# A change to a kernel

A Trainium2 kernel in Tile for eight cores. Each change is traced through the code before it is run; then its result is given, and at the end why.

## The inputs

From the reference program:

~~~python
kernel_name = 'mk_vit_tower_d1_tok_img512_r4_93eed6'
~~~

The reference program's inputs, by name, type and shape, before any split over the cores:

~~~text
x: bfloat16 [16, 3, 96, 96]
L0_tok_w: bfloat16 [128, 768]
L0_tok_b: bfloat16 [128]
L0_attn_w_q_u: bfloat16 [128, 512]
L0_attn_w_k_u: bfloat16 [128, 512]
L0_attn_w_v_u: bfloat16 [128, 512]
L0_attn_w_q_c: bfloat16 [128, 512]
L0_attn_w_k_c: bfloat16 [128, 512]
L0_attn_w_v_c: bfloat16 [128, 512]
L0_attn_w_out: bfloat16 [512, 128]
L0_ffn_Wg: bfloat16 [128, 8]
L0_ffn_W1: bfloat16 [8, 128, 512]
L0_ffn_b1: bfloat16 [8, 512]
L0_ffn_W2: bfloat16 [8, 512, 128]
L0_ffn_b2: bfloat16 [8, 128]
~~~

## The kernel

This version passes the check below.

~~~python
import concourse.bass as bass
from concourse import mybir
BF = mybir.dt.bfloat16
F32 = mybir.dt.float32
U32 = mybir.dt.uint32
ACT = mybir.ActivationFunctionType
ALU = mybir.AluOpType
AX = mybir.AxisListType
NEG = -1.0e30
EPS = 1e-5
EPS_A = 1.0013580322265625e-05
EPS_B = -1.3562384992837906e-08
EPS_HI = 0.0179443359375
EPS_LO = -5.5789947509765625e-05
def input_shard_spec():
    return {"x": (("core_a", "core_b", "hbm"), None, None, None)}
def kernel(tc, ins, outs):
    nc = tc.nc
    with (
        tc.sbuf_pool(name="sb", bufs=1) as sb,
        tc.psum_pool(name="ps", bufs=1) as ps,
        tc.manual_schedule(),
    ):
        _body(tc, nc, ins, outs, sb, ps)
def _body(tc, nc, ins, outs, sb, ps):
    x = ins["x"]
    out = outs[0]
    PE, DVE, AC, PL, SP = nc.tensor, nc.vector, nc.scalar, nc.gpsimd, nc.sync
    def f2(t):
        return t.rearrange("p a b -> p (a b)")
    def S(name, shape, dt=BF):
        return sb.tile(shape, dt, name=name)
    def P(name, shape, bank, dt=F32):
        return ps.tile(shape, dt, name=name, offset=bank * 2048)
    def mm(o, l, r, start, stop):
        PE.matmul(o, l, r, start=start, stop=stop, skip_group_check=True)
    w_sb = S("w_sb", [128, 2048])
    x_sb = S("x_sb", [128, 24, 96])
    wT = S("wT", [128, 16, 130])
    SP.dma_start(out=w_sb[:, 0:768], in_=ins["L0_tok_w"][:, :])
    xv = x[:, :, :, :].rearrange("b c (hp ph) w -> ph (b c hp) w", ph=16)
    ones1 = S("ones1", [128, 128])
    def fill_x(e, p0, p1, g, v):
        e.memset(x_sb[p0:p1, g:g + 6].rearrange("p a b -> p (a b)").bitcast(U32), v)
    PL.memset(ones1[:], 1.0)
    fill_x(DVE, 32, 64, 18, 0x3F803F80)
    fill_x(DVE, 32, 64, 0, 0x3F803F80)
    DVE.memset(w_sb[:, 768:1016], 0.0)
    fill_x(PL, 64, 128, 18, 0)
    fill_x(DVE, 64, 128, 0, 0)
    DVE.memset(w_sb[:, 1784:2048], 0.0)
    DVE.memset(wT[:, 7:16].rearrange("p a b -> p (a b)").bitcast(U32), 0)
    def load_x(e, c, g0, g1):
        e.dma_start(out=x_sb[16 * c:16 * c + 16, g0:g1, :], in_=xv[:, 6 * c + g0:6 * c + g1, :])
    load_x(AC, 0, 0, 24)
    load_x(SP, 2, 0, 6)
    load_x(SP, 1, 0, 24)
    load_x(PL, 2, 18, 24)
    PL.dma_start(out=w_sb[:, 768:769], in_=ins["L0_tok_b"][:].unsqueeze(1))
    AC.preload_act_table_set("natural_log_exp_and_others")
    wts = {}
    for nme in ["k_u", "q_u", "v_u", "q_c", "k_c", "w_out", "v_c"]:
        if nme == "w_out":
            wo = S("wo", [128, 4, 128])
            SP.dma_start(out=wo[:], in_=ins["L0_attn_w_out"][:, :].rearrange("(c p) e -> p c e", p=128))
            continue
        wts[nme] = S("w" + nme, [128, 512])
        SP.dma_start(out=wts[nme][:], in_=ins["L0_attn_w_" + nme][:, :])
    w1 = S("w1", [128, 8, 512])
    w2 = S("w2", [128, 32, 128])
    w1v = ins["L0_ffn_W1"][:, :, :].rearrange("e d f -> d e f")
    w2v = ins["L0_ffn_W2"][:, :, :].rearrange("e (fb f) d -> f (e fb) d", f=128)
    for i in (0, 4):
        SP.dma_start(out=w1[:, i:i + 4], in_=w1v[:, i:i + 4])
    for i in (0, 16):
        SP.dma_start(out=w2[:, i:i + 16], in_=w2v[:, i:i + 16])
    ident = S("ident", [128, 128])
    cmat = S("cmat", [128, 129])
    mq = S("mq", [128, 128])
    nid = S("nid", [128, 128])
    onesm = S("onesm", [128, 128])
    zero1 = S("zero1", [128, 1])
    maskc = S("maskc", [128, 4, 36])
    masks = S("masks", [128, 4, 36])
    maska = S("maska", [128, 36])
    maskr = S("maskr", [128, 36])
    a_t = S("a_t", [128, 8, 64])
    vuT = S("vuT", [128, 4, 2, 64])
    p_bds = [S(f"p_bd{i}", [128, 4, 72]) for i in range(2)]
    vT = S("vT", [128, 4, 2, 64])
    sq = S("sq", [128, 2, 64])
    b1t = S("b1t", [128, 128])
    b2t = S("b2t", [128, 128])
    two72 = S("two72", [128, 72])
    epsv = S("epsv", [128, 73])
    wg = S("wg", [128, 8])
    mhalf = S("mhalf", [72, 1], F32)
    PL.memset(mhalf[:], -0.5)
    DVE.memset(zero1[:], 0.0)
    DVE.memset(cmat[:, 128:129], 1.0 / 128)
    DVE.memset(onesm[:], 1.0 / 128)
    DVE.memset(sq[:], 0.0)
    PL.affine_select(
        out=ident[:], in_=ones1[:], pattern=[[-1, 128]], compare_op=ALU.is_equal,
        fill=0.0, base=0, channel_multiplier=1,
    )
    PL.memset(b1t[:], 0.0)
    PL.dma_start(out=wg[:], in_=ins["L0_ffn_Wg"][:, :])
    PL.dma_start(out=b1t[0:32, :], in_=ins["L0_ffn_b1"][:, :].rearrange("e (fb f) -> (e fb) f", f=128))
    mrs = S("mrs", [128, 72])
    epsr = S("epsr", [128, 1])
    DVE.memset(mrs[:], 0.0)
    DVE.memset(epsr[:], 0.0)
    DVE.memset(epsr[0:1], EPS_HI)
    DVE.memset(epsr[32:33], EPS_LO)
    DVE.tensor_scalar(cmat[:, 0:128], ident[:], 1.0 / 128, None, ALU.subtract)
    for im in range(2):
        sl = slice(64 * im, 64 * im + 64)
        PL.affine_select(
            out=masks[sl], in_=zero1[sl].unsqueeze(1).broadcast_to([64, 4, 36]),
            pattern=[[0, 4], [-1, 36]], compare_op=ALU.is_gt, fill=NEG, base=0, channel_multiplier=1,
        )
    for im in range(2):
        sl = slice(64 * im, 64 * im + 64)
        PL.affine_select(
            out=maska[sl], in_=ones1[sl, 0:36], pattern=[[1, 36]], compare_op=ALU.is_ge,
            fill=0.0, base=0, channel_multiplier=-1,
        )
    for im in range(2):
        sl = slice(64 * im, 64 * im + 64)
        PL.affine_select(
            out=maskc[sl], in_=zero1[sl].unsqueeze(1).broadcast_to([64, 4, 36]),
            pattern=[[0, 4], [-1, 36]], compare_op=ALU.is_ge, fill=NEG, base=0, channel_multiplier=1,
        )
    PL.memset(b2t[:], 0.0)
    for t in p_bds:
        PL.memset(t[:], 0.0)
    PL.memset(two72[:], 2.0)
    ndum = [0]
    def warm(n, bank):
        dm = P(f"dm{ndum[0]}", [128, 128], bank)
        ndum[0] += 1
        for _ in range(n):
            mm(dm[:], ones1[:], ones1[:], True, True)
    warm(21, 7)
    DVE.tensor_copy(w_sb[:, 1016:1784], w_sb[:, 0:768])
    DVE.memset(epsv[:], 0.0)
    DVE.memset(epsv[0:1], EPS_A)
    DVE.memset(epsv[32:33], EPS_B)
    DVE.memset(vuT[:], 0.0)
    def wv(q, n):
        return w_sb[:, q:q + 16 * n - 15:16]
    e0, e1 = AC.copy, DVE.tensor_copy
    pw = P("pwS", [64, 2, 129], 0)
    mm(pw[0:63, 0, :], wv(7, 63), cmat[:], True, True)
    mm(pw[0:63, 1, :], wv(15, 63), cmat[:], True, True)
    e0(wT[0:63, 7:16:8, 0:129], pw[0:63])
    xh = x_sb[:].rearrange("p (a b) (c q) -> p a (b c) q", b=6, q=16)
    for g, (a, b, ev) in enumerate([(1, 3, e0), (3, 5, e0), (5, 7, e1), (0, 1, e0)]):
        qs = range(a, b)
        n = len(qs)
        pw = P(f"pwT{g}", [128, 2, 129], g + 1)
        for j, q in enumerate(qs):
            mm(pw[:, j, :], wv(q, 128), cmat[:], True, True)
        ev(wT[:, a:b, 0:129], pw[:, 0:n])
        if g == 0:
            DVE.tensor_copy(xh[64:112, 0:4:3, :, 0:8], xh[0:48, 0:4:3, :, 8:16])
    warm(1, 7)
    qord = [7, 15, 1, 2, 3, 4, 0, 5, 6]
    x4 = x_sb[:, :, :].rearrange("p h (wp q) -> p q (h wp)", q=16)
    hT = P("hT", [128, 72], 6)
    def xs(q):
        return x4[0:128, q].rearrange("p (b t) -> p b t", t=36)[:, 0:4:3]
    for i, q in enumerate(qord):
        mm(hT[:].rearrange("p (b t) -> p b t", b=2), wT[0:128, q, 0:128], xs(q), i == 0, i == 8)
    hc = S("hc", [128, 72])
    sqv = sq[:, :, 0:36]
    AC.copy(hc[:], hT[:])
    AC.activation(sqv, hT[:].rearrange("p (a b) -> p a b", a=2), ACT.Square)
    hlo = S("hlo", [128, 72])
    DVE.memset(a_t[:], 0.0)
    DVE.memset(vT[:], 0.0)
    DVE.tensor_scalar(mq[:], ident[:], -0.25, None, ALU.mult)
    DVE.tensor_scalar(nid[:], ident[:], -1.0, None, ALU.mult)
    DVE.tensor_tensor(hlo[:], hT[:], hc[:], ALU.subtract)
    wgm = P("wgm", [128, 152], 3)
    mrp = wgm[0:1, 8:80]
    def mrow(i0, i1):
        for i in range(i0, i1):
            q = qord[i]
            mm(mrp.rearrange("p (b t) -> p b t", b=2), wT[0:128, q, 128:129], xs(q), i == 0, i == 8)
    pj = {}
    part = {"k_u": P("pk0", [128, 72], 7)[:], "v_u": wgm[:, 80:152]}
    def proj(nme, bank):
        pt = P("p" + nme, [128, 4, 72], bank)
        for blk in range(4):
            o = part[nme][:] if blk == 0 and nme in part else pt[:, blk, :]
            mm(o, wts[nme][:, 128 * blk:128 * blk + 128], hc[:], True, True)
        pj[nme] = pt
    varp = P("varp", [128, 73], 4)
    for q in qord[0:4]:
        mm(varp[0:1, 0:72].rearrange("p (b t) -> p b t", b=2), wT[0:128, q, 128:129], xs(q), True, True)
    proj("k_u", 0)
    mm(varp[:], ones1[:], epsv[:], True, False)
    mm(varp[:, 0:72], onesm[:], sqv, False, True)
    mm(varp[:, 72:73], sq[:].rearrange("p a b -> p (a b)"), onesm[:, 0:1], False, True)
    proj("v_u", 1)
    proj("q_c", 5)
    proj("q_u", 2)
    lnv = S("lnv", [128, 73], F32)
    rst = S("rst", [128, 73], F32)
    qk = {n: S("s" + n, [128, 4, 72]) for n in ["k_u", "q_u", "q_c", "k_c"]}
    AC.activation(qk["k_u"][:, 0], part["k_u"][:], ACT.Copy, scale=1.0 / 16)
    AC.activation(lnv[:], varp[:], ACT.Ln)
    AC.copy(vuT[:, 0, :, 0:36], part["v_u"][:].rearrange("p (b c) -> p b c", b=2))
    AC.activation(rst[:], lnv[:], ACT.Exp, scale=-0.5)
    rcol = rst[:, 72:73]
    rb = rst[:, 0:72].unsqueeze(1).broadcast_to([128, 4, 72])
    DVE.tensor_scalar(qk["k_u"][:, 1:4], pj["k_u"][:, 1:4], 1.0 / 16, None, ALU.mult)
    DVE.tensor_copy(vuT[:, 1:4, :, 0:36], pj["v_u"][:, 1:4].rearrange("p a (b c) -> p a b c", b=2))
    DVE.tensor_tensor(qk["q_c"][:], pj["q_c"][:], rb, ALU.mult)
    DVE.tensor_tensor(qk["q_u"][:], pj["q_u"][:], rb, ALU.mult)
    wgc = S("wgc", [128, 9])
    DVE.memset(wgc[:, 8:9], 0.0)
    wgp = wgm[:, 0:8]
    mrow(0, 9)
    mm(wgp, cmat[:, 0:128], wg[:], True, True)
    AC.preload_act_table_set("exp_and_others")
    PL.tensor_scalar(maskr[:], maska[:], rcol, None, ALU.mult)
    womn = S("womn", [128, 4])
    wt = wo
    n = 128
    while n > 32:
        n //= 2
        nx = S(f"wt{n}", [128, 4, n], F32)
        PL.tensor_tensor(nx[:], wt[:, :, 0:n], wt[:, :, n:2 * n], ALU.add)
        wt = nx
    PL.dma_start(out=b2t[0:8, :], in_=ins["L0_ffn_b2"][:, :])
    def scores(p, hp, lname, rname, start):
        for hh in range(4):
            for im in range(2):
                mm(
                    p[64 * im:64 * im + 36, 36 * hh:36 * hh + 36],
                    qk[lname][64 * hp:64 * hp + 64, hh, 36 * im:36 * im + 36],
                    qk[rname][64 * hp:64 * hp + 64, hh, 36 * im:36 * im + 36],
                    start, True,
                )
    sg = P("sg", [128, 2, 512], 0)
    for hp in range(2):
        mm(sg[:, hp, 0:144], ident[:], f2(masks[:]), True, False)
    aps = []
    for hp, bank in ((0, 5), (1, 4)):
        a = P(f"ap{hp}", [128, 144], bank)
        for hh in range(4):
            for im in range(2):
                mm(
                    a[64 * im:64 * im + 64, 36 * hh:36 * hh + 36],
                    vuT[64 * hp:64 * hp + 64, hh, im],
                    qk["q_c"][64 * hp:64 * hp + 64, hh, 36 * im:36 * im + 36],
                    True, True,
                )
        aps.append(a)
    for hp in range(2):
        scores(sg[:, hp, :], hp, "k_u", "q_u", False)
    proj("k_c", 6)
    proj("v_c", 2)
    scp = [P(f"sc{hp}", [128, 144], (7, 0)[hp]) for hp in range(2)]
    def cmask(hp):
        for im in range(2):
            sl = slice(64 * hp, 64 * hp + 64)
            mm(scp[hp][64 * im:64 * im + 64], ident[sl, sl], f2(maskc[sl]), True, False)
    th = S("th", [128, 2, 4, 36])
    for hp in range(2):
        AC.activation(f2(th[:, hp]), sg[:, hp, 0:144], ACT.Tanh, scale=rcol)
    for hp in range(2):
        DVE.tensor_tensor(
            a_t[:, 4 * hp:4 * hp + 4, 0:36],
            aps[hp][:].rearrange("p (b c) -> p b c", b=4),
            maskr[:].unsqueeze(1).broadcast_to([128, 4, 36]),
            ALU.mult,
        )
    DVE.tensor_copy(wgc[:, 0:8], wgp)
    wos = S("wos", [128, 4], F32)
    DVE.tensor_tensor(qk["k_c"][:], pj["k_c"][:], rb, ALU.mult)
    DVE.tensor_reduce(wos[:], wt[:], AX.X, ALU.add)
    DVE.tensor_scalar(womn[:], wos[:], -1.0 / 128, None, ALU.mult)
    sus = []
    for hp, bank in ((0, 5), (1, 4)):
        su = P(f"su{hp}", [128, 4, 36], bank)
        sus.append(su)
    def s_u(hp, rhs, start):
        for hh in range(4):
            for im in range(2):
                sl = slice(64 * im, 64 * im + 64)
                mm(sus[hp][sl, hh, :], a_t[sl, 4 * hp + hh, :], rhs(sl, hh), start and hh == 0, not start)
    for hp in range(2):
        s_u(hp, lambda sl, hh: ones1[sl, 0:36], True)
        if hp:
            cmask(0)
        s_u(hp, lambda sl, hh: th[sl, hp, hh, :], False)
    cmask(1)
    for hp in range(2):
        scores(scp[hp], hp, "q_c", "k_c", False)
    t2 = S("t2", [128, 2, 144], F32)
    pv = pj["v_c"][:].rearrange("p a (b c) -> p a b c", b=2)
    AC.copy(vT[:, 0:2, :, 0:36], pv[:, 0:2])
    for hp in range(2):
        AC.activation(t2[:, hp], f2(sus[hp][:]), ACT.Tanh, scale=1.0 / 32)
    AC.copy(vT[:, 2:4, :, 0:36], pv[:, 2:4])
    AC.copy(mrs[0:1], mrp)
    vws = [S(f"vw{i}", [128, 4, 128]) for i in range(2)]
    def vhead(hp, hh):
        return vT[64 * hp:64 * hp + 64, hh].rearrange("p a b -> p (a b)")
    vwp0a = P("vwp0a", [128, 2, 128], 1)
    vwp1a = P("vwp1a", [128, 2, 128], 6)
    vwpt = [[vwp0a], [vwp1a]]
    def vwp(h0, h1):
        for mean in (False, True):
            for hh in range(h0, h1):
                for hp in range(2):
                    sl = slice(64 * hp, 64 * hp + 64)
                    o = vwpt[hp][hh // 2][:, hh % 2, :]
                    r = womn[sl, hh:hh + 1].broadcast_to([64, 128]) if mean else wo[sl, hh, :]
                    mm(o, vhead(hp, hh), r, not mean and hh % 2 == 0, mean)
    vwp(0, 2)
    AC.activation(vws[0][:, 0:2], vwp0a[:], ACT.Copy, scale=rcol)
    wotp = P("wotp", [128, 4, 128], 2)
    woT = S("woT", [128, 4, 128])
    def wo_t(h0, h1):
        for hh in range(h0, h1):
            mm(wotp[:, hh, :] if hh < 3 else gwp[:, 64:192], wo[:, hh, :], ident[:], True, True)
    u = S("u", [128, 2, 144])
    for hp in range(2):
        DVE.scalar_tensor_tensor(u[:, hp], t2[:, hp], 1.0, f2(sus[hp][:]), ALU.add, ALU.mult)
    gw = S("gw", [128, 68])
    b1c = gw[:, 0:32]
    wog = gw[:, 32:68].rearrange("p (e h) -> p h e", h=4)
    gwp = P("gwp", [128, 192], 4)
    for hp in range(2):
        mm(scp[hp][:], mq[:], u[:, hp], False, False)
        wo_t(*((0, 3), (3, 4))[hp])
    AC.copy(woT[:, 0:3], wotp[:, 0:3])
    m = S("m", [128, 2, 4])
    zv = [t[:].rearrange("p (h k) -> p h k", k=36) for t in scp]
    for hp in range(2):
        DVE.tensor_reduce(m[:, hp], zv[hp], AX.X, ALU.max)
    def sub_max(hp):
        mm(zv[hp], nid[:], m[:, hp].unsqueeze(2).broadcast_to([128, 4, 36]), False, True)
    DVE.tensor_scalar(gw[:, 64:68], wos[:], 1.0 / 128, None, ALU.mult)
    DVE.tensor_copy(woT[:, 3], gwp[:, 64:192])
    for hp in range(2):
        sub_max(hp)
    gwv = gwp[:, 32:64].rearrange("p (e h) -> p h e", h=4)
    vwp0b = P("vwp0b", [128, 2, 128], 1)
    vwp1b = P("vwp1b", [128, 2, 128], 5)
    vwpt[0].append(vwp0b)
    vwpt[1].append(vwp1b)
    vwp(2, 4)
    mm(gwp[:, 0:32], b1t[:], ident[:, 0:32], True, True)
    for hh in range(4):
        mm(gwv[:, hh, :], woT[:, hh, :], wgc[:, 0:8], True, True)
    vgpt = [P(f"vgp{hp}", [128, 36], (6, 2)[hp]) for hp in range(2)]
    vgps = [t[:, 0:36].rearrange("p (h e) -> p h e", e=9) for t in vgpt]
    vwg = S("vwg", [128, 8, 9])
    pe = S("pe", [128, 2, 36, 4])
    sm = S("sm", [128, 2, 4], F32)
    rs = S("rs", [128, 2, 4])
    pn = S("pn", [128, 2, 36, 4])
    for hp in range(2):
        AC.activation(pe[:, hp].rearrange("p k h -> p h k"), zv[hp], ACT.Exp, scale=0.125)
    AC.activation(vws[1][:, 0:2], vwp1a[:], ACT.Copy, scale=rcol)
    AC.copy(gw[:, 0:64], gwp[:, 0:64])
    accb = P("acc", [72, 384], 7)
    acc = accb[:, 0:129]
    def fill(n):
        for _ in range(n):
            mm(accb[:, 256:384], two72[:], ones1[:], False, False)
    mm(acc[:, 128:129], two72[:], epsr[:], True, True)
    mm(accb[:, 256:384], two72[:], ones1[:], True, False)
    mm(acc[:, 0:128], hc[:], ident[:], True, False)
    mm(acc[:, 0:128], hlo[:], ident[:], False, False)
    AC.activation(vws[1][:, 2:4], vwp1b[:], ACT.Copy, scale=rcol)
    AC.activation(vws[0][:, 2:4], vwp0b[:], ACT.Copy, scale=rcol)
    for hp in range(2):
        DVE.tensor_reduce(sm[:, hp], pe[:, hp].rearrange("p k h -> p h k"), AX.X, ALU.add)
    for hp in range(2):
        with nc.allow_low_precision(reason="softmax weights are rounded to bf16 next"):
            DVE.reciprocal(rs[:, hp], sm[:, hp])
    for hp in range(2):
        DVE.tensor_tensor(pn[:, hp], pe[:, hp], rs[:, hp].unsqueeze(1).broadcast_to([128, 36, 4]), ALU.mult)
    for _ in range(2):
        mm(accb[0:64, 256:384], two72[:, 0:64], ones1[:], False, False)
    for hp in range(2):
        p_bd = p_bds[hp]
        ptps = [P(f"ptp{hp}{im}", [128, 4, 36], ((4, 3), (5, 0))[hp][im]) for im in range(2)]
        for im in range(2):
            for hh in range(4):
                mm(ptps[im][64 * im:64 * im + 36, hh, :], pn[:, hp, :, hh],
                   ident[:, 64 * im:64 * im + 36], True, True)
        for h0 in (0, 2):
            DVE.tensor_copy(p_bd[0:36, h0:h0 + 2, 0:36], ptps[0][0:36, h0:h0 + 2])
            AC.copy(p_bd[64:100, h0:h0 + 2, 36:72], ptps[1][64:100, h0:h0 + 2])
    for hp in range(2):
        for hh in range(4):
            mm(vgps[hp][:, hh, :], vhead(hp, hh), wog[64 * hp:64 * hp + 64, hh, :], True, True)
    for hp in range(2):
        DVE.tensor_scalar(vwg[:, 4 * hp:4 * hp + 4], vgps[hp], rcol, None, ALU.mult)
    lg = P("lg", [72, 9], 1)
    mm(lg[:], hc[:], wgc[:], True, False)
    mm(lg[:, 8:9], mrs[:], ones1[:, 0:1], False, False)
    for h in range(8):
        mm(acc[:, 0:128], p_bds[h // 4][:, h % 4, :], vws[h // 4][:, h % 4, :], False, h == 7)
    for h in range(8):
        mm(lg[:], p_bds[h // 4][:, h % 4, :], vwg[:, h, :], False, h == 7)
    groups = [(1, 1, 3), (2, 2, 3), (4, 3, 3), (1, 1, 3), (2, 2, 3), (4, 2, 2), (6, 1, 1)]
    b0s = [sum(nb * per for _, nb, per in groups[:i]) for i in range(len(groups))]
    fps = {}
    def region(gi):
        bank, nb, per = groups[gi]
        fps[gi] = P(f"f{gi}", [128, nb, 512], bank)
    def bias(gi, ks=None):
        bank, nb, per = groups[gi]
        if ks is None:
            region(gi)
        for k in ks or range(nb):
            s0 = b0s[gi] + k * per
            mm(fps[gi][:, k, 0:144 * per], b1t[:], ident[:, s0:s0 + per].unsqueeze(2).broadcast_to([128, per, 144]), True, False)
    def lay_bias(gi, ks=None):
        bank, nb, per = groups[gi]
        region(gi)
        for k in ks or range(nb):
            s0 = b0s[gi] + k * per
            DVE.tensor_copy(
                fps[gi][:, k, 0:144 * per].rearrange("p (a b) -> p a b", a=per),
                b1c[:, s0:s0 + per].unsqueeze(2).broadcast_to([128, per, 144]),
            )
    ss = S("ss", [72, 1], F32)
    sq2 = S("sq2", [72, 129])
    rs2 = S("rs2", [72, 1], F32)
    h2s = S("h2s", [72, 128])
    mx8 = S("mx8", [72, 8], F32)
    df = S("df", [72, 1], F32)
    idf = S("idf", [72, 72])
    dgt = S("dgt", [72, 72])
    hsr = S("hsr", [72, 128])
    hsn = S("hsn", [72, 128])
    xT = S("xT", [128, 2, 72])
    AC.activation(sq2[:], acc, ACT.Square, scale=128 ** -0.5, accum_out=ss[:])
    PL.tensor_tensor(rs2[:], ss[:], mhalf[:], ALU.pow)
    for gi in (1, 2):
        bias(gi)
    AC.copy(h2s[:], acc[:, 0:128])
    DVE.max(mx8[:], lg[:, 0:8])
    DVE.tensor_tensor(df[:], mx8[:, 0:1], mx8[:, 1:2], ALU.subtract)
    mcol = S("mcol", [72, 1], F32)
    DVE.tensor_copy(mcol[:], lg[:, 8:9])
    DVE.tensor_scalar(idf[:], ident[0:72, 0:72], df[:], 0.5, ALU.mult, ALU.mult)
    AC.activation(dgt[:], idf[:], ACT.Tanh, scale=rs2[:])
    DVE.tensor_scalar(hsr[:], h2s[:], rs2[:], 0.5, ALU.mult, ALU.mult)
    DVE.tensor_scalar(hsn[:], h2s[:], rs2[:], -0.5, ALU.mult, ALU.mult)
    AC.preload_act_table_set("gelu_and_others")
    xTp = P("xTp", [128, 2, 72], 0)
    mm(xTp[:], hsr[:], ident[0:72, 0:72].unsqueeze(1).broadcast_to([72, 2, 72]), True, False)
    for i in range(2):
        mm(xTp[:, i], (hsr, hsn)[i][:], dgt[:], False, True)
    bias(0)
    DVE.tensor_copy(xT[:], xTp[:])
    mdg = S("mdg", [72, 72])
    DVE.tensor_scalar(mdg[:], ident[0:72, 0:72], mcol[:], None, ALU.mult)
    def ffn1(gi):
        bank, nb, per = groups[gi]
        for j in range(nb * per):
            blk = b0s[gi] + j
            mm(fps[gi][:, j // per, 144 * (j % per):144 * (j % per) + 144],
               w1[:, blk // 4, 128 * (blk % 4):128 * (blk % 4) + 128], f2(xT[:]), False, True)
    gs = {}
    gv = {}
    def gelu(gi):
        bank, nb, per = groups[gi]
        n = nb * per
        g = S(f"g{gi}", [128, n, 144])
        AC.activation(g[:].rearrange("p (a b) c -> p a (b c)", a=nb), fps[gi][:, :, 0:144 * per], ACT.Gelu)
        gv[gi] = g
    accT = P("accT", [128, 72], 0)
    def ffn2(gi, j0=0):
        bank, nb, per = groups[gi]
        n = nb * per
        for j in range(j0, n):
            blk = b0s[gi] + j
            if gi < 5:
                mm(accT[:], w2[:, blk, :], gs[gi, j], blk == 0, blk == b0s[5] - 1)
            else:
                mm(acc[:, 0:128], gs[gi, j], w2[:, blk, :], False, False)
    def gsum(gi, j0=0, j1=None):
        j1 = j1 or gv[gi].shape[1]
        t = S(f"gs{gi}_{j0}", [128, j1 - j0, 72])
        DVE.tensor_tensor(t[:], gv[gi][:, j0:j1, 0:72], gv[gi][:, j0:j1, 72:144], ALU.add)
        for j in range(j0, j1):
            gs[gi, j] = t[:, j - j0, :]
    def both(gi, j, last):
        for i in range(2):
            mm(acc[:, 0:128], gv[gi][:, j, 72 * i:72 * i + 72], w2[:, b0s[gi] + j, :], False, last and i == 1)
    for gi in range(3):
        ffn1(gi)
        gelu(gi)
    mm(acc[:, 0:128], mdg[:], ones1[0:72, :], False, False)
    mm(acc[:, 0:128], two72[:], b2t[:], False, False)
    lay_bias(3)
    gsum(0)
    ffn1(3)
    gelu(3)
    ffn2(0)
    gsum(1)
    bias(4)
    ffn1(4)
    gelu(4)
    ffn2(1)
    gsum(2, 0, 5)
    gsum(2, 5, 9)
    lay_bias(6)
    bias(5)
    ffn1(5)
    gelu(5)
    ffn2(2)
    ffn1(6)
    gelu(6)
    gsum(3)
    ffn2(3)
    for j in range(2):
        for i in range(2):
            mm(accT[:], w2[:, b0s[4] + j, :], gv[4][:, j, 72 * i:72 * i + 72], False, False)
    gsum(4, 2, 6)
    ffn2(4, 2)
    gsum(5, 1, 4)
    accS = S("accS", [128, 72])
    DVE.tensor_copy(accS[:], accT[:])
    both(5, 0, False)
    both(6, 0, False)
    for j in range(1, 4):
        mm(acc[:, 0:128], gs[5, j], w2[:, b0s[5] + j, :], False, False)
    mm(acc[:, 0:128], accS[:], ident[:], False, True)
    ob = S("ob", [72, 128])
    AC.copy(ob[:], acc[:, 0:128])
    every = S("every", [36, 8, 256])
    with tc.collective(replica_groups=[list(range(8))], shared_outs=[every[:]], sems=1) as cc:
        (recv,) = cc.sems
        inc = cc.remote_dma_broadcast_einops(
            every[:], ob[:], remote_sem=recv, repeat="R (q two) f -> S q R (two f)", sizes={"two": 2}
        )
        cc.wait_inc(recv, inc, acquire=[every[:]])
    SP.dma_start(out=out[:, :, :].flatten().rearrange("(r q f) -> q r f", r=8, q=36), in_=every[:])
~~~

## The check

Each version is built for the chip and then run in the instruction-level simulator with its race detector on. The run must end, and the outputs must be finite and agree with the reference within bounds. A version can fail by a data race, a semaphore race, a deadlock, NaN or inf, wrong values, a read of memory that it has not written, or a refusal by the build. The simulator fills memory that was never written with NaN and refuses most reads of bytes that still belong to an earlier tile. Tile gives a tile its slot at its first write; tiles of one tag take their slots in the order in which the code first writes them, while other ready work may be reordered; a deadlock over slots is found when the kernel is built.

## Change 1, to the kernel above

~~~diff
--- before.py
+++ after.py
@@ -359,8 +359,8 @@
     mm(gwp[:, 0:32], b1t[:], ident[:, 0:32], True, True)
     for hh in range(4):
         mm(gwv[:, hh, :], woT[:, hh, :], wgc[:, 0:8], True, True)
-    vgpt = [P(f"vgp{hp}", [128, 36], (6, 2)[hp]) for hp in range(2)]
-    vgps = [t[:, 0:36].rearrange("p (h e) -> p h e", e=9) for t in vgpt]
+    vgpt = P("vgp", [128, 2, 36], 2)
+    vgps = [vgpt[:, hp].rearrange("p (h e) -> p h e", e=9) for hp in range(2)]
     vwg = S("vwg", [128, 8, 9])
     pe = S("pe", [128, 2, 36, 4])
     sm = S("sm", [128, 2, 4], F32)
@@ -392,23 +392,26 @@
         mm(accb[0:64, 256:384], two72[:, 0:64], ones1[:], False, False)
     for hp in range(2):
         p_bd = p_bds[hp]
-        ptps = [P(f"ptp{hp}{im}", [128, 4, 36], ((4, 3), (5, 0))[hp][im]) for im in range(2)]
+        pa, pb = [P(f"ptp{hp}{im}", [128, 4, 36], ((4, 3), (5, 0))[hp][im]) for im in range(2)]
+        pc = pa if hp else P("ptpc", [128, 4, 36], 6)
+        ptps = [[pc, pc, pa, pa], [pb] * 4]
         for im in range(2):
             for hh in range(4):
-                mm(ptps[im][64 * im:64 * im + 36, hh, :], pn[:, hp, :, hh],
+                mm(ptps[im][hh][64 * im:64 * im + 36, hh, :], pn[:, hp, :, hh],
                    ident[:, 64 * im:64 * im + 36], True, True)
         for h0 in (0, 2):
-            DVE.tensor_copy(p_bd[0:36, h0:h0 + 2, 0:36], ptps[0][0:36, h0:h0 + 2])
-            AC.copy(p_bd[64:100, h0:h0 + 2, 36:72], ptps[1][64:100, h0:h0 + 2])
+            DVE.tensor_copy(p_bd[0:36, h0:h0 + 2, 0:36], ptps[0][h0][0:36, h0:h0 + 2])
+            AC.copy(p_bd[64:100, h0:h0 + 2, 36:72], ptps[1][h0][64:100, h0:h0 + 2])
     for hp in range(2):
         for hh in range(4):
             mm(vgps[hp][:, hh, :], vhead(hp, hh), wog[64 * hp:64 * hp + 64, hh, :], True, True)
     for hp in range(2):
         DVE.tensor_scalar(vwg[:, 4 * hp:4 * hp + 4], vgps[hp], rcol, None, ALU.mult)
     lg = P("lg", [72, 9], 1)
-    mm(lg[:], hc[:], wgc[:], True, False)
-    mm(lg[:, 8:9], mrs[:], ones1[:, 0:1], False, False)
     for h in range(8):
+        if h == 2:
+            mm(lg[:], hc[:], wgc[:], True, False)
+            mm(lg[:, 8:9], mrs[:], ones1[:, 0:1], False, False)
         mm(acc[:, 0:128], p_bds[h // 4][:, h % 4, :], vws[h // 4][:, h % 4, :], False, h == 7)
     for h in range(8):
         mm(lg[:], p_bds[h // 4][:, h % 4, :], vwg[:, h, :], False, h == 7)
~~~

### Trace

1. The hunks, in the diff's order.
- Hunk 1: tiles `vgp0` (bank 6) and `vgp1` (bank 2), each `[128, 36]`, become one tile `vgp` `[128, 2, 36]` in bank 2. `vgps[hp]` becomes a view of `vgpt[:, hp]`.
- Hunk 2a: for hp=0 a new PSUM tile `ptpc` `[128, 4, 36]` in bank 6 takes heads 0 and 1 of the im=0 transposes. `ptps` becomes a table indexed by im and hh.
- Hunk 2b: the two copies per `h0` read `ptps[0][h0]` and `ptps[1][h0]`.
- Hunk 2c: the first two `lg` matmuls (bank 1) move inside the `acc` loop, before its h=2 matmul (bank 7).
- No semaphore is written by hand in these hunks, and no SBUF tile changes.

2. Shape of `vgp`. A row is 2*36*4 = 288 bytes, inside 2048. `vgpt[:, hp]` is `[128, 36]`, and `"p (h e) -> p h e"` with e=9 gives `[128, 4, 9]`. Group hp=0 covers columns 0..35 and hp=1 covers 36..71. `vgps[hp][:, hh, :]` is nine fp32 columns, so the last one (hp=1, hh=3) covers 63..71. All 72 columns are written by `mm(vgps[hp][:, hh, :], vhead(hp, hh), wog[...], True, True)` before either `DVE.tensor_scalar(vwg[:, 4 * hp:4 * hp + 4], vgps[hp], rcol, ...)`. No name is left dangling: `vgpt` has no other use and `vgps` is still indexed by hp.

3. Does the shared bank break values? All eight matmuls have start True, so each clears the written-bits of bank 2. The Trainium skill, on PSUM, says that the clear touches bits and not data, and harm comes only when an open group accumulates afterwards. Each of these eight is complete in one matmul and nothing adds onto it. The data of hp=0 survives the starts of hp=1.

4. Does the shared bank allow a collision? DVE could read columns 0..35 while PE writes columns 36..71 in bank 2. The same skill page says that disjoint columns of one bank and quadrant still collide, so a wait is needed on the hp=1 writes as well. In program order all eight matmuls precede both DVE reads. Within a single tensor, dependencies are tracked by bank between two engines, so the hp=0 read is placed after the last PE write of that tensor, hp=1 hh=3. Both readers are DVE, so no second reader is involved. Being one tile is what makes this safe; the suspicion closes on `vgpt = P("vgp", [128, 2, 36], 2)`.

5. Earlier and later owners of bank 2. Before: `pwT1`, `pq_u`, `pv_c`, then `wotp`, whose only reader is `AC.copy(woT[:, 0:3], wotp[:, 0:3])`, written well before the first `vgp` matmul. After: `f1` from group (2, 2, 3), banks 2 and 3, first written in `bias(1)` after both DVE reads. `gwv` needs `woT`, so PE has already depended on that AC copy. The sequence is a straight line with no cycle.

6. Earlier and later owners of bank 6. Before: `hT`, `pk_c`, then `vwp1a`. The reader of `vwp1a` is `AC.activation(vws[1][:, 0:2], vwp1a[:], ACT.Copy, scale=rcol)`. Could `vwp(2, 4)` still write there? For hh 2 and 3 the tile is `vwpt[1][1]`, which is `vwp1b` in bank 5, so no. The AC read is emitted before the transposes, so `ptpc`'s first write comes after it. That AC read needs only `vwp1a` and `rcol`, neither of which depends on a transpose, so no wait goes round in a circle. After: `f2` from (4, 3, 3) covers banks 4, 5 and 6 and is first written in `bias(2)`, after the DVE copies from `ptpc`, `ptp00` and `ptp10`. `f6` is later still.

7. The transposes by hand.
- hp=0: `pa` = `ptp00` (bank 4), `pb` = `ptp01` (bank 3), `pc` = `ptpc` (bank 6).
- im=0: hh=0 writes `pc[0:36, 0, :]`, hh=1 writes `pc[0:36, 1, :]`, hh=2 writes `pa[0:36, 2, :]`, hh=3 writes `pa[0:36, 3, :]`.
- im=1: hh=0..3 write `pb[64:100, hh, :]`.
- Copies: h0=0 reads `pc[0:36, 0:2]`; h0=2 reads `pa[0:36, 2:4]`; AC reads `pb[64:100, 0:2]` and then `2:4`.
- hp=1: `pa` = `ptp10` (bank 5), `pb` = `ptp11` (bank 0), and `pc` is `pa`, so the tile is written and read as before.

8. Is an unwritten half read? `ptpc` heads 2 and 3 and `ptp00` heads 0 and 1 are never written, but the copies for those heads go to the other tile, because `h0` selects `ptps[0][0]` = `pc` and `ptps[0][2]` = `pa`. A two-head slice starting at 0 or 2 never crosses the split. Partitions 36..63 are not read either. This closes.

9. Is the conditional tile created twice? `pc = pa if hp else P("ptpc", ...)` calls `P` only for hp=0. The names `ptpc` and `vgp` meet no other name. The Python names `pa`, `pb` and `pc` hide nothing that is used later; `pj`, `pv` and `P` are distinct.

10. Collisions among the transposes. On hp=0 DVE may copy from bank 6 while PE still writes banks 4 and 3: different banks. AC reads bank 3 while DVE reads 6 or 4: different banks. On hp=1 DVE uses bank 5 and AC bank 0, each a single tensor with the bank tracked. Each operand is legal: PE writes PSUM in fp32 as before, and DVE and AC each read one PSUM input into SBUF.

11. The moved `lg` start. The PE order is now acc h=0, acc h=1, `mm(lg[:], hc[:], wgc[:], True, False)`, `mm(lg[:, 8:9], mrs[:], ones1[:, 0:1], False, False)`, acc h=2..7, then lg h=0..7. The start clears bits in bank 1 only, while `acc` lives in bank 7, so `acc`'s partial sum keeps its bits. The second matmul adds to column 8, whose bit the first one set, and the eight later ones add to all nine columns. The Trainium skill states that matmuls start and complete in program order, so the start precedes every accumulation.

12. Could `lg` be stuck on bank 1? Its earlier owner `vwp0b` is read by `AC.activation(vws[0][:, 2:4], vwp0b[:], ...)`, emitted earlier. Acc h=0 and h=1 need only `vws[0][:, 0:2]` and the first half of `p_bd0`. Acc h=2 needs that AC result in any case. `wgc[:, 0:8]` and `mrs[0:1]` were written long before. No wait depends on a later instruction. `f0`, the next owner of bank 1, is first written after `DVE.max` and the copy into `mcol`.

13. Values. The same products are added in the same order within `acc` and within `lg`; `vwg`, `p_bd` and their layouts are unchanged.

14. Weighing. No fault was met in any hunk. The riskiest new access is the DVE read of `vgps[0]` in the bank that PE writes for hp=1. It is closed by the single tile `vgp`, with all eight matmuls ahead of the read and bank-level dependencies within a tensor. The reuse of bank 6 comes next and is closed by the earlier AC read of `vwp1a`. The forecast is that the version passes.

Verdict before the run: it passes the check (chance of passing: 94 in 100).

### Result

The version failed with a data race.

~~~text
concourse.bass_interp.WorkerRaceCondition: Worker process crashed during simulation: 1 (exit code 1), 2 (exit code 1), 3 (exit code 1), 4 (exit code 1), 5 (exit code 1), 6 (exit code 1), 7 (exit code 1), 8 (exit code 1)
Worker 1 raised bass_rust.PsumBankConflict: PSUM bank conflict (core 0): PE WRITE(vgp_497) and the earlier PE WRITE(vgp_497) both use PSUM bank 2, partitions 0-31, and nothing orders them: the earlier instruction is PE instruction #444 and engine PE is only synchronized with PE instructions through #392. PSUM collision: two Tensor Engine matmuls from different row tiles (stationary operands at SBUF partitions 0 and 64, tiling mode 64x128) write the same PSUM bank quadrant (partitions 0-127 and 0-127) without ordering. The PE array runs different row tiles of one tiling mode concurrently; on tr [cut]
Prior Instruction I-554 :  PE Matmult out=[dt.float32@vgp_497_set+27:[[72, 128], [1, 9]]] in=[dt.bfloat16@gw_466_set+35:[[68, 64], [4, 9]], dt.bfloat16@vT_155_set+384:[[512, 64], [1, 128]]] start_tensor_calc=True stop_tensor_calc=True tile_size=(64, 128) tile_position=(0, 0) ldweights=False  layer=timed_kernel
Current Instruction I-555 :  PE Matmult out=[dt.float32@vgp_497_set+36:[[72, 128], [1, 9]]] in=[dt.bfloat16@gw_466_set+4384:[[68, 64], [4, 9]], dt.bfloat16@vT_155_set+32768:[[512, 64], [1, 128]]] start_tensor_calc=True stop_tensor_calc=True tile_size=(64, 128) tile_position=(64, 0) ldweights=False  layer=timed_kernel
Prior Instruction Traceback:
File "kernel.py", line 24, in kernel
_body(tc, nc, ins, outs, sb, ps)
File "kernel.py", line 407, in _body
mm(vgps[hp][:, hh, :], vhead(hp, hh), wog[64 * hp:64 * hp + 64, hh, :], True, True)
File "kernel.py", line 36, in mm
PE.matmul(o, l, r, start=start, stop=stop, skip_group_check=True)
~~~

## Trying a fix

The message names two PE writes of `vgp` in bank 2, I-554 and I-555. The earlier writes from column 27 (hp=0, hh=3: 3*9), with its stationary operand at partition 0. The current one writes from column 36 (hp=1, hh=0), with its operand at partition 64. `vhead(hp, hh)` starts at `64 * hp`, so the two run on different row tiles of mode 64x128, and Tile adds nothing beyond queue order between them. `vgpt = P("vgp", [128, 2, 36], 2)` set this off by merging banks 6 and 2; distinct columns do not help. Each hp needs its own bank. Banks 6 and 2 serve again: `ptpc` is written before `vgp0` and read by one DVE copy, for which `vgp0` can wait. The other `hp` pairs keep separate banks.

~~~diff
--- before.py
+++ after.py
@@ -360,6 +360,6 @@
     for hh in range(4):
         mm(gwv[:, hh, :], woT[:, hh, :], wgc[:, 0:8], True, True)
-    vgpt = P("vgp", [128, 2, 36], 2)
-    vgps = [vgpt[:, hp].rearrange("p (h e) -> p h e", e=9) for hp in range(2)]
+    vgpt = [P(f"vgp{hp}", [128, 36], (6, 2)[hp]) for hp in range(2)]
+    vgps = [t[:, 0:36].rearrange("p (h e) -> p h e", e=9) for t in vgpt]
     vwg = S("vwg", [128, 8, 9])
     pe = S("pe", [128, 2, 36, 4])
~~~

The two row tiles now write banks 6 and 2, so no quadrant is shared. The new risk is bank 6 passing from `vwp1a` to `ptpc` to `vgp0`. The last first write waits for the DVE copy with hp=0 and h0=0, which needs only earlier transposes, so no cycle forms. `f2` then follows the DVE read of `vgp0`. The split transposes and the moved `lg` start stay; both keep full-row operands, which leaves little room for a hidden second fault. Chance of passing: 93 in 100.

The patched version passed the check.

The run confirms that separate banks cure the conflict, and that the reuse of bank 6 by `ptpc` and then `vgp0` passes; the patched version was not run on a chip. The patch gives up the merged `vgp` tile and makes `vgp0` wait for the DVE copy out of `ptpc`. The split transposes and the moved `lg` start stay, neither tested alone. "Each hp needs its own bank" is too strong: an explicit wait between the row tiles could also order them.

## Why change 1 failed

The rule that decides is in the Trainium skill's PSUM page: different row tiles may not write one PSUM bank at the same time, and software must order them. Before the change, `(6, 2)[hp]` kept the two row tiles in separate banks. A chip would be exposed too: the page measured error 1004 for such pairs at four or more fp32 columns per matmul, and these write nine. This kernel on a chip: not run.

The trace in hindsight. Step 4 went wrong. It asked only about PE against DVE and closed with "Being one tile is what makes this safe". Tile's bank-level dependencies within a tensor put waits between two engines; two TensorE writes get queue order alone, which does not suffice across row tiles of one tiling mode.

Step 3 examined the same eight matmuls for written-bits only. Step 11's appeal to in-order matmuls serves `lg`, whose matmuls all contract over 128 partitions, but it does not order the writes of different row tiles of one tiling mode into a bank. Step 14 then ranked the DVE read as the riskiest access and never named the PE pair.

The printed code showed it: `64 * hp` in both operands, against `(6, 2)[hp]` in the deleted line, which the patched version has again. The kernel does the same with `vwp0a` in bank 1 and `vwp1a` in bank 6, and with `aps` in banks 5 and 4.

To carry over. When a change merges PSUM tiles into one bank, compare the start partitions of the stationary operands of the matmuls that write it. Different row tiles of one tiling mode that write the same quadrants need separate banks or an explicit order, since one Tile tensor and PE queue order do not supply it. The passing kernel's `s_u` does put two row tiles into one bank, but on disjoint partitions `sl`.
